# A change to a kernel

A Trainium2 kernel in Tile for eight cores. Each change is traced through the code before it is run; then its result is given, and at the end why.

## The inputs

From the reference program:

~~~python
kernel_name = 'mk_seq_postln_d1_jaxref_r4_554610'
~~~

The reference program's inputs, by name, type and shape, before any split over the cores:

~~~text
L0_attn_x: bfloat16 [1, 2048, 512]
L0_attn_w_qkv: bfloat16 [512, 1536]
L0_attn_w_out: bfloat16 [512, 512]
L0_attn_q_gain: bfloat16 [16]
L0_ffn_gate_w: bfloat16 [512, 8]
L0_ffn_w_gate: bfloat16 [8, 512, 352]
L0_ffn_w_up: bfloat16 [8, 512, 352]
L0_ffn_w_down: bfloat16 [8, 352, 512]
L0_ffn_sw_gate: bfloat16 [512, 704]
L0_ffn_sw_up: bfloat16 [512, 704]
L0_ffn_sw_down: bfloat16 [704, 512]
~~~

## The kernel

This version passes the check below.

~~~python
import numpy as np
import concourse.bass as bass
import concourse.tile as tile
from concourse import mybir
BF = mybir.dt.bfloat16
F32 = mybir.dt.float32
I32 = mybir.dt.int32
ACTF = mybir.ActivationFunctionType
ALU = mybir.AluOpType
AX = mybir.AxisListType
GROUPS = [list(range(8))]
S, D, NH, HD = 2048, 512, 16, 32
NT = S // 128
E, HE = 8, 352
GAIN_SAFE = 40.0
HT = 28
HID = 704 + E * HE
def input_shard_spec() -> dict[str, tuple]:
    return {}
def _rope_tables():
    half = HD // 2
    inv = np.float32(10000.0) ** (-np.arange(half, dtype=np.float32) / np.float32(half))
    theta = np.arange(S, dtype=np.float32)[:, None] * inv[None, :].astype(np.float32)
    c, s = np.cos(theta), np.sin(theta)
    a = np.concatenate([c, s], axis=1)
    b = np.concatenate([-s, c], axis=1)
    t = np.stack([a, b], axis=0).astype(np.float32)
    t = t.reshape(2, 4, 4, 128, HD).transpose(1, 3, 0, 2, 4)
    t = np.repeat(t[:, :, :, :, None, :], 2, axis=4)
    return np.ascontiguousarray(t.reshape(4, 128, 2, 256))
def _tile_units():
    bounds = [0, 704] + [704 + HE * (e + 1) for e in range(E)]
    res = []
    for t in range(HT):
        lo, hi = 128 * t, min(128 * (t + 1), HID)
        us = [(u, max(bounds[u], lo), min(bounds[u + 1], hi)) for u in range(E + 1)
              if max(bounds[u], lo) < min(bounds[u + 1], hi)]
        main = us[-1][0]
        pre = (us[0][0], us[0][2] - lo) if len(us) > 1 else None
        res.append((main, pre, hi - lo))
    return res
def kernel(tc: tile.TileContext, ins: dict, outs: list) -> None:
    nc = tc.nc
    x = ins["L0_attn_x"]
    w_qkv = ins["L0_attn_w_qkv"]
    w_out = ins["L0_attn_w_out"]
    q_gain = ins["L0_attn_q_gain"]
    gate_w = ins["L0_ffn_gate_w"]
    w_gate, w_up, w_down = ins["L0_ffn_w_gate"], ins["L0_ffn_w_up"], ins["L0_ffn_w_down"]
    sw_gate, sw_up, sw_down = ins["L0_ffn_sw_gate"], ins["L0_ffn_sw_up"], ins["L0_ffn_sw_down"]
    out = outs[0]
    rope_tab = nc.inline_tensor(_rope_tables(), name="rope_tab")
    from contextlib import ExitStack
    with ExitStack() as st:
        cp = st.enter_context(tc.tile_pool(name="const", bufs=1))
        wk = st.enter_context(tc.tile_pool(name="work", bufs=2))
        ps_y = st.enter_context(tc.tile_pool(name="ps_y", bufs=1, space=bass.MemoryType.PSUM))
        ps = st.enter_context(tc.tile_pool(name="ps", bufs=3, space=bass.MemoryType.PSUM))
        st_s = ExitStack()
        ps_s = st_s.enter_context(tc.tile_pool(name="ps_s", bufs=2, space=bass.MemoryType.PSUM))
        xT = [cp.tile([128, 4, 512], BF, name=f"xT{c}") for c in range(4)]
        wq = cp.tile([128, 4, 3, 64], BF, name="wq")
        gains = cp.tile([128, 2], BF, name="gains")
        gall = cp.tile([1, NH], BF, name="gall")
        tab = [cp.tile([128, 2, 256], F32, name=f"tab{c}") for c in range(4)]
        def load_x(c):
            nc.sync.dma_start_transpose(out=xT[c][:], in_=x[0, 512 * c:512 * (c + 1), :])
        load_x(0)
        apid = nc.scalar.partition_id()
        for j in range(3):
            nc.scalar.dma_start(
                out=wq[:, :, j, :],
                in_=w_qkv[:, bass.ds(apid * 64 + 512 * j, 64)].rearrange("(k p) n -> p k n", p=128))
        nc.scalar.dma_start(out=tab[0][:], in_=rope_tab[0])
        nc.scalar.dma_start(out=gains[:], in_=q_gain[bass.ds(apid * 2, 2)].partition_broadcast(128))
        load_x(1)
        pid = nc.sync.partition_id()
        nc.sync.dma_start(out=tab[1][:], in_=rope_tab[1])
        load_x(2)
        load_x(3)
        for c in range(2, 4):
            nc.sync.dma_start(out=tab[c][:], in_=rope_tab[c])
        nc.sync.dma_start(out=gall[:], in_=q_gain[:].unsqueeze(0))
        warm = cp.tile([128, 128], BF, name="warm")
        nc.vector.memset(warm[:], 0.0)
        pw = ps.tile([128, 4, 128], F32, tag="ps", name="pw")
        for i in range(42):
            nc.tensor.matmul(pw[:, i % 4, :], lhsT=warm[:], rhs=warm[:], start=True, stop=True)
        ident = cp.tile([128, 128], BF, name="ident")
        nc.gpsimd.memset(ident[:], 1.0)
        nc.gpsimd.affine_select(out=ident[:], in_=ident[:], pattern=[[-1, 128]], compare_op=ALU.is_equal,
                                fill=0.0, base=0, channel_multiplier=1)
        tri = cp.tile([128, 128], BF, name="tri")
        nc.gpsimd.memset(tri[:], 0.0)
        nc.gpsimd.affine_select(out=tri[:], in_=tri[:], pattern=[[1, 128]], compare_op=ALU.is_ge,
                                fill=-30000.0, base=0, channel_multiplier=-1)
        mhalf = cp.tile([128, 16], F32, name="mhalf")
        nc.gpsimd.memset(mhalf[:], -0.5)
        gf = cp.tile([128, 2], F32, name="gf")
        nc.vector.tensor_copy(gf[:], gains[:])
        g16 = cp.tile([128, 16], F32, name="g16")
        nc.vector.memset(g16[:], 1.0)
        nc.vector.tensor_copy(g16[:].rearrange("p (t q h) -> p t q h", q=2, h=2)[:, :, 0, :],
                              gf[:].unsqueeze(1).to_broadcast([128, 4, 2]))
        ngf = cp.tile([128, 2], F32, name="ngf")
        nc.vector.tensor_scalar(out=ngf[:], in0=gf[:], scalar1=-1.0, scalar2=None, op0=ALU.mult)
        negabs = cp.tile([128, 2], F32, name="negabs")
        nc.vector.tensor_tensor(out=negabs[:], in0=gf[:], in1=ngf[:], op=ALU.min)
        shift = cp.tile([128, NT, 2], BF, name="shift")
        nc.vector.tensor_copy(shift[:], negabs[:].unsqueeze(1).to_broadcast([128, NT, 2]))
        nat, qT, kT, va = [], [], [], []
        for c in range(4):
            n = cp.tile([128, 8, 128], BF, name=f"nat{c}")
            nc.gpsimd.memset(n[:].bitcast(I32), 0)
            nv = n[:].rearrange("p (t q) f -> p t q f", q=2)
            nc.gpsimd.memset(nv[:, :, 1, 32:33], 1.0)
            nc.gpsimd.memset(nv[:, :, 1, 96:97], 1.0)
            nat.append(n)
            qT.append(cp.tile([128, 512], BF, name=f"qT{c}"))
            kT.append(cp.tile([128, 512], BF, name=f"kT{c}"))
            v = cp.tile([128, 4, 2, 33], BF, name=f"va{c}")
            nc.gpsimd.memset(v[:, :, :, 32:33], 1.0)
            va.append(v)
        def prep(c, wide=None):
            if wide is None:
                pqk = ps.tile([128, 8, 2, 32], F32, tag="ps", name="pqk")[:]
                pv = ps.tile([128, 4, 64], F32, tag="ps", name="pv")[:]
            else:
                both = wide.tile([128, 2, 512], F32, tag="sT", name="pqkv")
                pqk = both[:, 0, :].rearrange("p (a b f) -> p a b f", a=8, b=2)
                pv = both[:, 1, 0:256].rearrange("p (t f) -> p t f", t=4)
            for t in range(4):
                for k in range(4):
                    nc.tensor.matmul(pqk[:, 2 * t:2 * t + 2].rearrange("p a b f -> p (a b f)"),
                                     lhsT=xT[c][:, k, 128 * t:128 * (t + 1)],
                                     rhs=wq[:, k, 0:2, :], start=(t == 0 and k == 0), stop=(t == 3 and k == 3),
                                     skip_group_check=True)
            for t in range(4):
                for k in range(4):
                    nc.tensor.matmul(pv[:, t, :], lhsT=xT[c][:, k, 128 * t:128 * (t + 1)], rhs=wq[:, k, 2, :],
                                     start=(t == 0 and k == 0), stop=(t == 3 and k == 3), skip_group_check=True)
            yield
            sq = wk.tile([128, 16, 32], F32, name="sq")
            qk_ = wk.tile([128, 8, 2, 32], F32, name="qk_")
            nc.scalar.copy(qk_[:], pqk)
            nc.scalar.activation(sq[:], qk_[:].rearrange("p a b f -> p (a b) f"), ACTF.Square)
            nc.scalar.copy(va[c][:, :, :, 0:32], pv.rearrange("p t (h f) -> p t h f", h=2))
            yield
            ra = wk.tile([128, 8, 32], F32, name="ra")
            rb = wk.tile([128, 8, 32], F32, name="rb")
            t1 = qk_[:, :, 0, 0:16].unsqueeze(2).to_broadcast([128, 8, 2, 16])
            t2 = qk_[:, :, 0, 16:32].unsqueeze(2).to_broadcast([128, 8, 2, 16])
            nc.vector.tensor_tensor(out=ra[:].rearrange("p a (b f) -> p a b f", b=2), in0=t1,
                                    in1=tab[c][:, 0].rearrange("p (a b f) -> p a b f", b=2, f=16), op=ALU.mult)
            nc.vector.tensor_tensor(out=rb[:].rearrange("p a (b f) -> p a b f", b=2), in0=t2,
                                    in1=tab[c][:, 1].rearrange("p (a b f) -> p a b f", b=2, f=16), op=ALU.mult)
            nv = nat[c][:].rearrange("p (t q) f -> p t q f", q=2)
            for h in range(2):
                nc.gpsimd.tensor_copy(nv[:, :, 0, 32 + 64 * h:33 + 64 * h], shift[:, 4 * c:4 * c + 4, h:h + 1])
            nc.gpsimd.tensor_tensor(out=ra[:], in0=ra[:], in1=rb[:], op=ALU.add)
            yield
            ss = wk.tile([128, 16], F32, name="ss")
            nc.vector.tensor_reduce(out=ss[:], in_=sq[:], axis=AX.X, op=ALU.add)
            nc.vector.tensor_scalar(out=ss[:], in0=ss[:], scalar1=1e-6, scalar2=None, op0=ALU.add)
            rn = wk.tile([128, 8, 2], F32, name="rn")
            rsqrt(rn[:].rearrange("p a h -> p (a h)"), ss[:], 16, g16[:])
            yield
            nc.vector.tensor_tensor(out=nat[c][:, :, 64:96], in0=qk_[:, :, 1, :],
                                    in1=rn[:, :, 1:2].to_broadcast([128, 8, 32]), op=ALU.mult)
            nc.vector.tensor_tensor(out=nat[c][:, :, 0:32], in0=ra[:],
                                    in1=rn[:, :, 0:1].to_broadcast([128, 8, 32]), op=ALU.mult)
            yield
            if wide is not None and c == 0:
                both2 = wide.tile([128, 2, 1024], BF, tag="sT", name="pq0")
                pq = [both2[:, j, 0:512] for j in range(2)]
            else:
                one = ps.tile([128, 2, 512], BF, tag="ps", name="pq")
                pq = [one[:, j, :] for j in range(2)]
            for j in (1, 0):
                for t in range(4):
                    nc.tensor.transpose(pq[j][:, 128 * t:128 * (t + 1)], nat[c][:, 2 * t + j, :], ident[:])
            yield
            (nc.scalar.copy if c == 0 else nc.vector.tensor_copy)(kT[c][:], pq[1])
            nc.vector.tensor_copy(qT[c][:], pq[0])
        def rsqrt(dst, src, n, scale):
            y = wk.tile([128, n], F32, name="rs_y")
            h = wk.tile([128, n], F32, name="rs_h")
            t = wk.tile([128, n], F32, name="rs_t")
            nc.vector.tensor_scalar(out=y[:].bitcast(I32), in0=src.bitcast(I32), scalar1=-0.5, scalar2=1597463007.0,
                                    op0=ALU.mult, op1=ALU.add)
            nc.vector.tensor_scalar(out=h[:], in0=src, scalar1=0.5, scalar2=None, op0=ALU.mult)
            ys = wk.tile([128, n], F32, name="rs_ys")
            for i in range(2):
                nc.vector.tensor_tensor(out=t[:], in0=y[:], in1=y[:], op=ALU.mult)
                nc.vector.tensor_tensor(out=t[:], in0=t[:], in1=h[:], op=ALU.mult)
                nc.vector.scalar_tensor_tensor(out=dst if i == 1 else y[:], in0=t[:], scalar=1.5,
                                               in1=ys[:] if i == 1 else y[:], op0=ALU.subtract, op1=ALU.mult)
                if i == 0:
                    nc.gpsimd.tensor_tensor(out=ys[:], in0=y[:], in1=scale, op=ALU.mult)
        def run(gen):
            for _ in gen:
                pass
        def true_max():
            nc.vector.memset(shift[:], 0.0)
            for c in range(4):
                run(prep(c))
            for t in range(NT):
                for h in range(2):
                    c = t // 4
                    mx = wk.tile([128, 4], F32, name="mx")
                    for b in range(c + 1):
                        n = 512 if b < c else 128 * (t % 4 + 1)
                        pS = ps.tile([128, 512], F32, tag="ps", name="pS")
                        r = slice(64 * h, 64 * h + 64)
                        nc.tensor.matmul(pS[:, 0:n], lhsT=qT[c][r, 128 * (t % 4):128 * (t % 4 + 1)],
                                         rhs=kT[b][r, 0:n], start=True, stop=True, tile_position=(64 * h, 0))
                        sS = wk.tile([128, 512], F32, name="sS", tag="hf", bufs=1)
                        nc.vector.tensor_copy(sS[:, 0:n], pS[:, 0:n])
                        if b == c:
                            nc.gpsimd.affine_select(out=sS[:, n - 128:n], in_=sS[:, n - 128:n], pattern=[[-1, 128]],
                                                    compare_op=ALU.is_ge, fill=-3.0e38, base=0, channel_multiplier=1)
                        nc.vector.tensor_reduce(out=mx[:, b:b + 1], in_=sS[:, 0:n], axis=AX.X, op=ALU.max)
                    m1 = wk.tile([128, 1], F32, name="m1")
                    nc.vector.tensor_reduce(out=m1[:], in_=mx[:, 0:c + 1], axis=AX.X, op=ALU.max)
                    nc.vector.tensor_scalar(out=shift[:, t, h:h + 1], in0=m1[:], scalar1=-1.0, scalar2=None, op0=ALU.mult)
        xo = [cp.tile([128, 512], BF, name=f"xo{i}") for i in range(2)]
        for i in range(2):
            nc.sync.dma_start(out=xo[i][:], in_=x[0, bass.ds(pid * 128 + 1024 * i, 128), :])
        wo = cp.tile([128, 4, 512], BF, name="wo")
        nc.sync.dma_start(out=wo[:], in_=w_out[:, :].rearrange("(k p) n -> p k n", p=128))
        gw = cp.tile([128, 4, E], BF, name="gw")
        nc.sync.dma_start(out=gw[:], in_=gate_w[:, :].rearrange("(k p) n -> p k n", p=128))
        wg = cp.tile([128, 4, 128 * HT], BF, name="wg")
        wu = cp.tile([128, 4, 128 * HT], BF, name="wu")
        wd = cp.tile([128, HT, 512], BF, name="wd")
        nc.gpsimd.memset(wg[:, :, HID:], 0.0)
        nc.gpsimd.memset(wu[:, :, HID:], 0.0)
        nc.gpsimd.memset(wd[64:128, HT - 1, :], 0.0)
        wdf = w_down[:, :, :].rearrange("e h d -> (e h) d")
        def load_gu(lo, n, g, u):
            for dst, src in ((wg, g), (wu, u)):
                for k in range(4):
                    nc.sync.dma_start(out=dst[:, k, lo:lo + n], in_=src[128 * k:128 * (k + 1), :])
        load_gu(0, 704, sw_gate, sw_up)
        for t in range(5):
            nc.sync.dma_start(out=wd[:, t, :], in_=sw_down[128 * t:128 * (t + 1), :])
        nc.sync.dma_start(out=wd[0:64, 5, :], in_=sw_down[640:704, :])
        nc.sync.dma_start(out=wd[64:128, 5, :], in_=wdf[0:64, :])
        td = 6
        for e in range(E):
            load_gu(704 + HE * e, HE, w_gate[e], w_up[e])
            while td < HT and 128 * td < 704 + HE * (e + 1):
                n = min(128, HID - 128 * td)
                nc.sync.dma_start(out=wd[0:n, td, :], in_=wdf[128 * td - 704:128 * td - 704 + n, :])
                td += 1
        ysend = [cp.tile([128, 8, 64], BF, name=f"ysend{i}") for i in range(2)]
        yrecv = [cp.tile([128, 8, 64], BF, name=f"yrecv{i}") for i in range(2)]
        def attn(c, ps_s):
            py = ps_y.tile([128, 4, 2, 33], F32, name="py")
            nk = 4 * c + 4
            sTs = {}
            def qk(kt):
                j = kt - 4 * c
                q0 = 128 * j if j > 0 else 0
                sT = ps_s.tile([128, 2, 512], F32, name="sT", tag="sT")
                for h in range(2):
                    r = slice(64 * h, 64 * h + 64)
                    nc.tensor.matmul(sT[:, h, q0:512], lhsT=kT[kt // 4][r, 128 * (kt % 4):128 * (kt % 4 + 1)],
                                     rhs=qT[c][r, q0:512], start=True, stop=True, tile_position=(64 * h, 0))
                if j >= 0:
                    for h in range(2):
                        nc.tensor.matmul(sT[:, h, q0:q0 + 128], lhsT=ident[:], rhs=tri[:], start=False, stop=True,
                                         skip_group_check=True)
                sTs[kt] = sT
            def pvmm(kt, pT):
                for s in range(max(kt - 4 * c, 0), 4):
                    for h in range(2):
                        nc.tensor.matmul(py[:, s, h, :], lhsT=pT[:, h, 128 * s:128 * (s + 1)],
                                         rhs=va[kt // 4][:, kt % 4, h, :],
                                         start=(kt == 0 and s == 0 and h == 0), stop=(kt == 4 * c + s),
                                         skip_group_check=True)
            qk(0)
            prev = None
            for kt in range(nk):
                j = kt - 4 * c
                q0 = 128 * j if j > 0 else 0
                if kt + 1 < nk:
                    qk(kt + 1)
                sT = sTs.pop(kt)
                pT = wk.tile([128, 2, 512], BF, name="pT", bufs=3)
                nc.scalar.activation(pT[:, :, q0:512], sT[:, :, q0:512], ACTF.Exp)
                if prev is not None:
                    pvmm(*prev)
                prev = (kt, pT)
                yield
            pvmm(*prev)
            yield
            rs = wk.tile([128, 8], F32, name="rs")
            pyf = py[:].rearrange("p s h f -> p (s h) f")
            nc.vector.reciprocal(rs[:], pyf[:, :, 32])
            o = 4 * (c % 2)
            nc.vector.tensor_tensor(
                out=ysend[c // 2][:, o:o + 4, :].rearrange("p s (h f) -> p (s h) f", h=2),
                in0=pyf[:, :, 0:32], in1=rs[:].unsqueeze(2).to_broadcast([128, 8, 32]), op=ALU.mult)
        def a2a(i):
            with tc.collective(replica_groups=GROUPS, shared_outs=[yrecv[i][:]], sems=1) as cc:
                inc = cc.remote_dma_broadcast_einops(yrecv[i][:], ysend[i][:], remote_sem=cc.sems[0],
                                                     rearrange="R p S f -> S p R f")
                cc.wait_inc(cc.sems[0], inc, acquire=[yrecv[i][:]])
        def ln_stats(src):
            stt = wk.tile([128, 6], F32, name="bnst")
            nc.vector.bn_stats(stt[:], src)
            mv = wk.tile([128, 2], F32, name="mv")
            nc.vector.bn_aggr(mv[:], stt[:])
            rstd = wk.tile([128, 1], F32, name="rstd")
            ve = wk.tile([128, 1], F32, name="ve")
            nc.vector.tensor_scalar(out=ve[:], in0=mv[:, 1:2], scalar1=1e-5, scalar2=None, op0=ALU.add)
            nc.gpsimd.tensor_tensor(out=rstd[:], in0=ve[:], in1=mhalf[:, 0:1], op=ALU.pow)
            return mv, rstd
        def ln_apply(dst, src, mv, rstd):
            nc.vector.tensor_scalar(out=dst, in0=src, scalar1=mv[:, 0:1], scalar2=rstd[:],
                                    op0=ALU.subtract, op1=ALU.mult)
        def transpose4(dst, src):
            p = ps.tile([128, 4, 128], BF, tag="ps", name="tp4")
            for k in range(4):
                nc.tensor.transpose(p[:, k, :], src[:, 128 * k:128 * (k + 1)], ident[:])
            nc.vector.tensor_copy(dst[:], p[:])
        outT = [cp.tile([128, 512], BF, name=f"o{i}") for i in range(2)]
        allb = cp.tile([128, 8, 512], BF, name="allb")
        allT = [allb, allb]
        hTs, hbs, hls, cbs = [None] * 2, [None] * 2, [None] * 2, [None] * 2
        def head(i, ps, pr_):
            yf = yrecv[i][:].rearrange("p r f -> p (r f)")
            pr = ps.tile([128, 512], F32, tag="ps", name="pr")
            nc.tensor.matmul(pr[:], lhsT=ident[:], rhs=xo[i][:], start=True, stop=False)
            yT = wk.tile([128, 4, 128], BF, name="yT", bufs=1)
            transpose4(yT, yf)
            yield
            for k in range(4):
                nc.tensor.matmul(pr[:], lhsT=yT[:, k, :], rhs=wo[:, k, :], start=False, stop=(k == 3))
            yield
            mv, rstd = ln_stats(pr[:])
            yield
            hb = wk.tile([128, 512], BF, name="hb")
            ln_apply(hb[:], pr[:], mv, rstd)
            hT = wk.tile([128, 4, 128], BF, name="hT")
            yield
            transpose4(hT, hb)
            hf = wk.tile([128, 512], F32, name="hf", tag="hf", bufs=1)
            ln_apply(hf[:], pr[:], mv, rstd)
            hl = wk.tile([128, 512], BF, name="hl")
            nc.gpsimd.tensor_tensor(out=hl[:], in0=hf[:], in1=hb[:], op=ALU.subtract)
            hTs[i], hbs[i], hls[i] = hT, hb, hl
            yield
            hlT = wk.tile([128, 4, 128], BF, name="hlT", bufs=1)
            ps = pr_
            transpose4(hlT, hl)
            pl = ps.tile([128, E], F32, tag="ps", name="pl")
            for k in range(4):
                nc.tensor.matmul(pl[:], lhsT=hT[:, k, :], rhs=gw[:, k, :], start=(k == 0), stop=False)
            for k in range(4):
                nc.tensor.matmul(pl[:], lhsT=hlT[:, k, :], rhs=gw[:, k, :], start=False, stop=(k == 3))
            yield
            m8 = wk.tile([128, 8], F32, name="m8")
            nc.vector.max(out=m8[:], in_=pl[:])
            lc = wk.tile([128, E], F32, name="lc")
            nc.vector.tensor_scalar(out=lc[:], in0=pl[:], scalar1=m8[:, 0:1], scalar2=None, op0=ALU.subtract)
            ex = wk.tile([128, E], F32, name="ex")
            sm = wk.tile([128, 1], F32, name="sm")
            nc.scalar.activation(ex[:], lc[:], ACTF.Exp, accum_out=sm[:])
            rc = wk.tile([128, 1], F32, name="rc")
            nc.vector.reciprocal(rc[:], sm[:])
            msk = wk.tile([128, E], F32, name="msk")
            nc.vector.tensor_scalar(out=msk[:], in0=pl[:], scalar1=m8[:, 1:2], scalar2=rc[:],
                                    op0=ALU.is_ge, op1=ALU.mult)
            comb = wk.tile([128, E], BF, name="comb")
            nc.vector.tensor_tensor(out=comb[:], in0=ex[:], in1=msk[:], op=ALU.mult)
            yield
            cb = wk.tile([128, E, 128], BF, name="cb")
            cbs[i] = cb
            for g in range(2):
                pc = ps.tile([128, 4, 128], F32, tag="ps", name="pc")
                for e in range(4):
                    nc.tensor.matmul(pc[:, e, :], lhsT=comb[:, 4 * g + e:4 * g + e + 1].to_broadcast([128, 128]),
                                     rhs=ident[:], start=(e == 0), stop=(e == 3), skip_group_check=True)
                nc.vector.tensor_copy(cb[:, 4 * g:4 * g + 4, :], pc[:])
                yield
        def ffn(i, ps, pool, tag):
            units = _tile_units()
            held, pfs = {}, []
            left = [HT // 2]
            def gu(b):
                hT = hTs[i]
                pgu = pool.tile([128, 2, 2, 128], F32, tag=tag, name="pgu")
                for u, w_ in enumerate((wg, wu)):
                    for m in range(2):
                        T = 2 * b + m
                        for k in range(4):
                            nc.tensor.matmul(pgu[:, u, m, :], lhsT=w_[:, k, 128 * T:128 * (T + 1)],
                                             rhs=hT[:, k, :], start=(u == 0 and m == 0 and k == 0), stop=(k == 3),
                                             skip_group_check=True)
                th = wk.tile([128, 2, 128], BF, name="th", bufs=3)
                a_ = wk.tile([128, 2, 128], F32, name="a_", bufs=3)
                au = wk.tile([128, 2, 128], BF, name="au", bufs=5)
                nc.scalar.activation(th[:], pgu[:, 0], ACTF.Tanh, scale=0.5)
                nc.vector.scalar_tensor_tensor(out=a_[:], in0=th[:], scalar=1.0, in1=pgu[:, 0],
                                               op0=ALU.add, op1=ALU.mult)
                nc.vector.scalar_tensor_tensor(out=au[:], in0=a_[:], scalar=0.5, in1=pgu[:, 1],
                                               op0=ALU.mult, op1=ALU.mult)
                held[b] = au
            def md(b):
                au = held.pop(b)
                e0, e1 = units[2 * b][0], units[2 * b + 1][0]
                if e1 == 0:
                    gT = au
                else:
                    cb = cbs[i]
                    gT = wk.tile([128, 2, 128], BF, name="gT", bufs=3)
                    if e0 == e1:
                        nc.vector.tensor_tensor(out=gT[:], in0=au[:], in1=cb[:, e0 - 1:e0, :].to_broadcast([128, 2, 128]),
                                                op=ALU.mult)
                    for m in range(2):
                        main, pre, _ = units[2 * b + m]
                        if e0 != e1:
                            if main == 0:
                                nc.vector.tensor_copy(gT[:, m, :], au[:, m, :])
                            else:
                                nc.vector.tensor_tensor(out=gT[:, m, :], in0=au[:, m, :], in1=cb[:, main - 1, :],
                                                        op=ALU.mult)
                        if pre is not None:
                            pe, n = pre
                            if pe == 0:
                                nc.vector.tensor_copy(gT[0:n, m, :], au[0:n, m, :])
                            else:
                                nc.vector.tensor_tensor(out=gT[0:n, m, :], in0=au[0:n, m, :], in1=cb[0:n, pe - 1, :],
                                                        op=ALU.mult)
                if not pfs:
                    pfs.append(ps.tile([128, 512], F32, tag="ps", name="pf"))
                    nc.tensor.matmul(pfs[0][:], lhsT=ident[:], rhs=hbs[i][:], start=True, stop=False)
                    nc.tensor.matmul(pfs[0][:], lhsT=ident[:], rhs=hls[i][:], start=False, stop=False)
                left[0] -= 1
                for m in range(2):
                    nc.tensor.matmul(pfs[0][:], lhsT=gT[:, m, :], rhs=wd[:, 2 * b + m, :],
                                     start=False, stop=(left[0] == 0 and m == 1))
            def fin():
                mv, rstd = ln_stats(pfs[0][:])
                ln_apply(outT[i][:], pfs[0][:], mv, rstd)
            return gu, md, fin
        def final(i):
            with tc.collective(replica_groups=GROUPS, shared_outs=[allT[i][:]], sems=1) as cc:
                inc = cc.remote_dma_broadcast_einops(allT[i][:], outT[i][:], remote_sem=cc.sems[0],
                                                     repeat="R p f -> S p R f")
                cc.wait_inc(cc.sems[0], inc, acquire=[allT[i][:]])
            nc.sync.dma_start(out=out[0, 1024 * i:1024 * (i + 1), :].rearrange("(r p) f -> p r f", p=128),
                              in_=allT[i][:])
        def pump(gen, n):
            for _ in range(n):
                next(gen, None)
        ET = mybir.EngineType
        with tc.manual_schedule(engines={ET.Pool, ET.PE}):
            p = [prep(0, ps_s), prep(1, ps_s), prep(2), prep(3)]
            a0, a1 = attn(0, ps_s), attn(1, ps_s)
            with tc.manual_schedule(engines={ET.Activation, ET.DVE}):
                for w in ("p0 p0 p1 p1 p0 p0 p0 p2 p2 p0 p1 p0 a0 p3 a0 p1 p1 a0 a0 p1 p2 a0 p1 p3 a1 a0 p2 p2 "
                          "a1 a1 p2 p3 p2 a1 a1 p3 p3 a1 a1 a1 a1 p3 a1 p3").split():
                    next((p if w[0] == "p" else (a0, a1))[int(w[1])], None)
            a2a(0)
            h0 = head(0, ps, ps)
            gu0, md0, fin0 = ffn(0, ps, ps, "ps")
            run_ = {4: ("h",), 5: ("h",), 6: ("h",), 7: ("h",), 8: ("h",), 9: (("g", 0),), 10: ("h",),
                    11: (("g", 1),), 12: (("m", 0),)}
            run3 = {0: ("h", "h"), 1: ("h", ("g", 2)), 2: (("m", 1),)}
            for n in range(3, 15):
                run3[n] = (("g", 3 + (n - 3) // 2),) if n % 2 else (("m", 2 + (n - 4) // 2),)
            def do(items, h, gu, md):
                for it in items:
                    if it == "h":
                        pump(h, 1)
                    else:
                        (gu if it[0] == "g" else md)(it[1])
            for n, _ in enumerate(attn(2, ps_s)):
                do(run_.get(n, ()), h0, gu0, md0)
            for n, _ in enumerate(attn(3, ps_s)):
                do(run3.get(n, ()), h0, gu0, md0)
            a2a(1)
            st_s.close()
            st_f = ExitStack()
            psf = st_f.enter_context(tc.tile_pool(name="psf", bufs=4, space=bass.MemoryType.PSUM, reuse_waits="tile"))
            h1 = head(1, psf, ps)
            gu1, md1, fin1 = ffn(1, psf, psf, "ps")
            do((("g", 9), ("m", 8), ("g", 10), ("m", 9)), h1, gu0, md0)
            pump(h1, 1)
            do((("g", 11),), h1, gu0, md0)
            pump(h1, 1)
            do((("m", 10), ("g", 12)), h1, gu0, md0)
            pump(h1, 2)
            do((("m", 11), ("g", 13), ("m", 12), ("m", 13)), h1, gu0, md0)
            pump(h1, 1)
            order = [0] + list(range(2, 14)) + [1]
            gu1(order[0])
            gu1(order[1])
            pump(h1, 1)
            gu1(order[2])
            pump(h1, 1)
            gu1(order[3])
            pump(h1, 9)
            fin0()
            final(0)
            for n, b in enumerate(order):
                md1(b)
                if n + 4 < len(order):
                    gu1(order[n + 4])
            fin1()
            final(1)
            st_f.close()
        ngall = cp.tile([1, NH], F32, name="ngall")
        nc.vector.tensor_scalar(out=ngall[:], in0=gall[:], scalar1=-1.0, scalar2=None, op0=ALU.mult)
        nc.vector.tensor_tensor(out=ngall[:], in0=ngall[:], in1=gall[:], op=ALU.max)
        gmax = cp.tile([1, 1], F32, name="gmax")
        nc.vector.tensor_reduce(out=gmax[:], in_=ngall[:], axis=AX.X, op=ALU.max)
        flag = cp.tile([1, 1], I32, name="flag")
        nc.vector.tensor_scalar(out=flag[:], in0=gmax[:], scalar1=GAIN_SAFE, scalar2=None, op0=ALU.is_gt)
        _, (unsafe,) = nc.values_load_multi_w_load_instructions(flag[0:1, 0:1], min_val=0, max_val=1)
        with tc.If(unsafe > 0):
            true_max()
            for c in range(4):
                run(prep(c))
            with tc.tile_pool(name="ps_s2", bufs=2, space=bass.MemoryType.PSUM) as ps_s2:
                for c in range(4):
                    run(attn(c, ps_s2))
            for i in range(2):
                a2a(i)
                run(head(i, ps, ps))
                gu, md, fin = ffn(i, ps, ps, "ps")
                for b in range(HT // 2):
                    gu(b)
                    md(b)
                fin()
                final(i)
~~~

## The check

Each version is built for the chip and then run in the instruction-level simulator with its race detector on. The run must end, and the outputs must be finite and agree with the reference within bounds. A version can fail by a data race, a semaphore race, a deadlock, NaN or inf, wrong values, a read of memory that it has not written, or a refusal by the build. The simulator fills memory that was never written with NaN and refuses most reads of bytes that still belong to an earlier tile. Tile gives a tile its slot at its first write; tiles of one tag take their slots in the order in which the code first writes them, while other ready work may be reordered; a deadlock over slots is found when the kernel is built.

## Change 1, to the kernel above

~~~diff
--- before.py
+++ after.py
@@ -26,8 +26,7 @@
     b = np.concatenate([-s, c], axis=1)
     t = np.stack([a, b], axis=0).astype(np.float32)
     t = t.reshape(2, 4, 4, 128, HD).transpose(1, 3, 0, 2, 4)
-    t = np.repeat(t[:, :, :, :, None, :], 2, axis=4)
-    return np.ascontiguousarray(t.reshape(4, 128, 2, 256))
+    return np.ascontiguousarray(t)
 def _tile_units():
     bounds = [0, 704] + [704 + HE * (e + 1) for e in range(E)]
     res = []
@@ -62,7 +61,7 @@
         wq = cp.tile([128, 4, 3, 64], BF, name="wq")
         gains = cp.tile([128, 2], BF, name="gains")
         gall = cp.tile([1, NH], BF, name="gall")
-        tab = [cp.tile([128, 2, 256], F32, name=f"tab{c}") for c in range(4)]
+        tab = [cp.tile([128, 2, 4, 32], F32, name=f"tab{c}") for c in range(4)]
         def load_x(c):
             nc.sync.dma_start_transpose(out=xT[c][:], in_=x[0, 512 * c:512 * (c + 1), :])
         load_x(0)
@@ -71,8 +70,8 @@
             nc.scalar.dma_start(
                 out=wq[:, :, j, :],
                 in_=w_qkv[:, bass.ds(apid * 64 + 512 * j, 64)].rearrange("(k p) n -> p k n", p=128))
-        nc.scalar.dma_start(out=tab[0][:], in_=rope_tab[0])
         nc.scalar.dma_start(out=gains[:], in_=q_gain[bass.ds(apid * 2, 2)].partition_broadcast(128))
+        nc.sync.dma_start(out=tab[0][:], in_=rope_tab[0])
         load_x(1)
         pid = nc.sync.partition_id()
         nc.sync.dma_start(out=tab[1][:], in_=rope_tab[1])
@@ -83,9 +82,11 @@
         nc.sync.dma_start(out=gall[:], in_=q_gain[:].unsqueeze(0))
         warm = cp.tile([128, 128], BF, name="warm")
         nc.vector.memset(warm[:], 0.0)
-        pw = ps.tile([128, 4, 128], F32, tag="ps", name="pw")
-        for i in range(42):
-            nc.tensor.matmul(pw[:, i % 4, :], lhsT=warm[:], rhs=warm[:], start=True, stop=True)
+        pw = ps_y.tile([128, 4, 128], F32, name="pw", tag="py")
+        def keep_warm(n):
+            for i in range(n):
+                nc.tensor.matmul(pw[:, i % 4, :], lhsT=warm[:], rhs=warm[:], start=True, stop=True)
+        keep_warm(42)
         ident = cp.tile([128, 128], BF, name="ident")
         nc.gpsimd.memset(ident[:], 1.0)
         nc.gpsimd.affine_select(out=ident[:], in_=ident[:], pattern=[[-1, 128]], compare_op=ALU.is_equal,
@@ -96,18 +97,6 @@
                                 fill=-30000.0, base=0, channel_multiplier=-1)
         mhalf = cp.tile([128, 16], F32, name="mhalf")
         nc.gpsimd.memset(mhalf[:], -0.5)
-        gf = cp.tile([128, 2], F32, name="gf")
-        nc.vector.tensor_copy(gf[:], gains[:])
-        g16 = cp.tile([128, 16], F32, name="g16")
-        nc.vector.memset(g16[:], 1.0)
-        nc.vector.tensor_copy(g16[:].rearrange("p (t q h) -> p t q h", q=2, h=2)[:, :, 0, :],
-                              gf[:].unsqueeze(1).to_broadcast([128, 4, 2]))
-        ngf = cp.tile([128, 2], F32, name="ngf")
-        nc.vector.tensor_scalar(out=ngf[:], in0=gf[:], scalar1=-1.0, scalar2=None, op0=ALU.mult)
-        negabs = cp.tile([128, 2], F32, name="negabs")
-        nc.vector.tensor_tensor(out=negabs[:], in0=gf[:], in1=ngf[:], op=ALU.min)
-        shift = cp.tile([128, NT, 2], BF, name="shift")
-        nc.vector.tensor_copy(shift[:], negabs[:].unsqueeze(1).to_broadcast([128, NT, 2]))
         nat, qT, kT, va = [], [], [], []
         for c in range(4):
             n = cp.tile([128, 8, 128], BF, name=f"nat{c}")
@@ -121,14 +110,26 @@
             v = cp.tile([128, 4, 2, 33], BF, name=f"va{c}")
             nc.gpsimd.memset(v[:, :, :, 32:33], 1.0)
             va.append(v)
+        gf = cp.tile([128, 2], F32, name="gf")
+        nc.gpsimd.tensor_copy(gf[:], gains[:])
+        g16 = cp.tile([128, 16], F32, name="g16")
+        nc.gpsimd.memset(g16[:], 1.0)
+        nc.gpsimd.tensor_copy(g16[:].rearrange("p (t q h) -> p t q h", q=2, h=2)[:, :, 0, :],
+                              gf[:].unsqueeze(1).to_broadcast([128, 4, 2]))
+        ngf = cp.tile([128, 2], F32, name="ngf")
+        nc.gpsimd.tensor_scalar(out=ngf[:], in0=gf[:], scalar1=-1.0, scalar2=None, op0=ALU.mult)
+        negabs = cp.tile([128, 2], F32, name="negabs")
+        nc.gpsimd.tensor_tensor(out=negabs[:], in0=gf[:], in1=ngf[:], op=ALU.min)
+        shift = cp.tile([128, NT, 2], BF, name="shift")
+        nc.gpsimd.tensor_copy(shift[:], negabs[:].unsqueeze(1).to_broadcast([128, NT, 2]))
         def prep(c, wide=None):
             if wide is None:
                 pqk = ps.tile([128, 8, 2, 32], F32, tag="ps", name="pqk")[:]
                 pv = ps.tile([128, 4, 64], F32, tag="ps", name="pv")[:]
             else:
-                both = wide.tile([128, 2, 512], F32, tag="sT", name="pqkv")
-                pqk = both[:, 0, :].rearrange("p (a b f) -> p a b f", a=8, b=2)
-                pv = both[:, 1, 0:256].rearrange("p (t f) -> p t f", t=4)
+                pqk = wide.tile([128, 2, 512], F32, tag="sT", name="pqkv")[:, 0, :].rearrange(
+                    "p (a b f) -> p a b f", a=8, b=2)
+                pv = ps.tile([128, 4, 64], F32, tag="ps", name="pv")[:]
             for t in range(4):
                 for k in range(4):
                     nc.tensor.matmul(pqk[:, 2 * t:2 * t + 2].rearrange("p a b f -> p (a b f)"),
@@ -148,12 +149,13 @@
             yield
             ra = wk.tile([128, 8, 32], F32, name="ra")
             rb = wk.tile([128, 8, 32], F32, name="rb")
-            t1 = qk_[:, :, 0, 0:16].unsqueeze(2).to_broadcast([128, 8, 2, 16])
-            t2 = qk_[:, :, 0, 16:32].unsqueeze(2).to_broadcast([128, 8, 2, 16])
-            nc.vector.tensor_tensor(out=ra[:].rearrange("p a (b f) -> p a b f", b=2), in0=t1,
-                                    in1=tab[c][:, 0].rearrange("p (a b f) -> p a b f", b=2, f=16), op=ALU.mult)
-            nc.vector.tensor_tensor(out=rb[:].rearrange("p a (b f) -> p a b f", b=2), in0=t2,
-                                    in1=tab[c][:, 1].rearrange("p (a b f) -> p a b f", b=2, f=16), op=ALU.mult)
+            for dst, half in ((ra, 0), (rb, 1)):
+                nc.vector.tensor_tensor(
+                    out=dst[:].rearrange("p (t q) (b f) -> p t q b f", q=2, b=2),
+                    in0=qk_[:, :, 0, 16 * half:16 * half + 16].rearrange("p (t q) f -> p t q f", q=2).unsqueeze(3)
+                    .to_broadcast([128, 4, 2, 2, 16]),
+                    in1=tab[c][:, half].rearrange("p t (b f) -> p t b f", b=2).unsqueeze(2)
+                    .to_broadcast([128, 4, 2, 2, 16]), op=ALU.mult)
             nv = nat[c][:].rearrange("p (t q) f -> p t q f", q=2)
             for h in range(2):
                 nc.gpsimd.tensor_copy(nv[:, :, 0, 32 + 64 * h:33 + 64 * h], shift[:, 4 * c:4 * c + 4, h:h + 1])
@@ -171,8 +173,8 @@
                                     in1=rn[:, :, 0:1].to_broadcast([128, 8, 32]), op=ALU.mult)
             yield
             if wide is not None and c == 0:
-                both2 = wide.tile([128, 2, 1024], BF, tag="sT", name="pq0")
-                pq = [both2[:, j, 0:512] for j in range(2)]
+                pq = [ps.tile([128, 512], BF, tag="ps", name="pqq")[:],
+                      wide.tile([128, 2, 1024], BF, tag="sT", name="pqk0")[:, 0, 0:512]]
             else:
                 one = ps.tile([128, 2, 512], BF, tag="ps", name="pq")
                 pq = [one[:, j, :] for j in range(2)]
@@ -256,7 +258,7 @@
         ysend = [cp.tile([128, 8, 64], BF, name=f"ysend{i}") for i in range(2)]
         yrecv = [cp.tile([128, 8, 64], BF, name=f"yrecv{i}") for i in range(2)]
         def attn(c, ps_s):
-            py = ps_y.tile([128, 4, 2, 33], F32, name="py")
+            py = ps_y.tile([128, 4, 2, 33], F32, name="py", tag="py")
             nk = 4 * c + 4
             sTs = {}
             def qk(kt):
@@ -459,11 +461,21 @@
         ET = mybir.EngineType
         with tc.manual_schedule(engines={ET.Pool, ET.PE}):
             p = [prep(0, ps_s), prep(1, ps_s), prep(2), prep(3)]
-            a0, a1 = attn(0, ps_s), attn(1, ps_s)
+            at = [attn(0, ps_s), attn(1, ps_s), attn(2, ps_s), attn(3, ps_s)]
             with tc.manual_schedule(engines={ET.Activation, ET.DVE}):
-                for w in ("p0 p0 p1 p1 p0 p0 p0 p2 p2 p0 p1 p0 a0 p3 a0 p1 p1 a0 a0 p1 p2 a0 p1 p3 a1 a0 p2 p2 "
-                          "a1 a1 p2 p3 p2 a1 a1 p3 p3 a1 a1 a1 a1 p3 a1 p3").split():
-                    next((p if w[0] == "p" else (a0, a1))[int(w[1])], None)
+                for w in ("p0 p0 w15 p1 p1 p0 p0 p0 w8 p2 p2 p0 w10 p1 p0 a0 p3 a0 p1 p1 a0 a0 p1 p2 a0 p1 p3 a0 a1 p2 "
+                          "p2 a1 a1 a1 p2 p3 a1 p2 p3 p3 a1 a1 a1 a1 a1 a2 p3 p3").split():
+                    if w[0] == "w":
+                        keep_warm(int(w[1:]))
+                    else:
+                        next((p if w[0] == "p" else at)[int(w[1])], None)
+                ngall = cp.tile([1, NH], F32, name="ngall")
+                nc.vector.tensor_scalar(out=ngall[:], in0=gall[:], scalar1=-1.0, scalar2=None, op0=ALU.mult)
+                nc.vector.tensor_tensor(out=ngall[:], in0=ngall[:], in1=gall[:], op=ALU.max)
+                gmax = cp.tile([1, 1], F32, name="gmax")
+                nc.vector.tensor_reduce(out=gmax[:], in_=ngall[:], axis=AX.X, op=ALU.max)
+                flag = cp.tile([1, 1], I32, name="flag")
+                nc.vector.tensor_scalar(out=flag[:], in0=gmax[:], scalar1=GAIN_SAFE, scalar2=None, op0=ALU.is_gt)
             a2a(0)
             h0 = head(0, ps, ps)
             gu0, md0, fin0 = ffn(0, ps, ps, "ps")
@@ -478,9 +490,9 @@
                         pump(h, 1)
                     else:
                         (gu if it[0] == "g" else md)(it[1])
-            for n, _ in enumerate(attn(2, ps_s)):
+            for n, _ in enumerate(at[2], 1):
                 do(run_.get(n, ()), h0, gu0, md0)
-            for n, _ in enumerate(attn(3, ps_s)):
+            for n, _ in enumerate(at[3]):
                 do(run3.get(n, ()), h0, gu0, md0)
             a2a(1)
             st_s.close()
@@ -513,13 +525,6 @@
             fin1()
             final(1)
             st_f.close()
-        ngall = cp.tile([1, NH], F32, name="ngall")
-        nc.vector.tensor_scalar(out=ngall[:], in0=gall[:], scalar1=-1.0, scalar2=None, op0=ALU.mult)
-        nc.vector.tensor_tensor(out=ngall[:], in0=ngall[:], in1=gall[:], op=ALU.max)
-        gmax = cp.tile([1, 1], F32, name="gmax")
-        nc.vector.tensor_reduce(out=gmax[:], in_=ngall[:], axis=AX.X, op=ALU.max)
-        flag = cp.tile([1, 1], I32, name="flag")
-        nc.vector.tensor_scalar(out=flag[:], in0=gmax[:], scalar1=GAIN_SAFE, scalar2=None, op0=ALU.is_gt)
         _, (unsafe,) = nc.values_load_multi_w_load_instructions(flag[0:1, 0:1], min_val=0, max_val=1)
         with tc.If(unsafe > 0):
             true_max()
~~~

### Trace

1. Hunks, in order.
 - `_rope_tables`: drops the `np.repeat` and the flattening; returns shape (4,128,2,4,32).
 - `tab`: becomes [128,2,4,32] F32, 1024 B per partition instead of 2048.
 - `tab[0]` load moves from the scalar queue to the sync queue.
 - `pw` moves from tag `ps` (3 slots) to `ps_y` tag `py` (1 slot); `keep_warm(n)` is added.
 - The `gf`, `g16`, `ngf`, `negabs`, `shift` chain moves from Vector to GpSimd, after the `nat`/`va` memsets.
 - `prep` with `wide`: `pqk` stays on an `sT` tile, `pv` goes to tag `ps`.
 - RoPE multiplies: five-dimensional views with a broadcast table.
 - `pq` for c == 0: q half on a `ps` tile, k half on an `sT` tile.
 - `py` gets an explicit tag.
 - Schedule string: new order, `w` tokens, list `at`, one step of `a2`; the flag arithmetic moves inside.
 - The `enumerate(at[2], 1)` and `enumerate(at[3])` loops; the old flag block is deleted.

2. Table contents. The stacked array (2,2048,32) becomes (2,4,4,128,32) and is transposed to (4,128,2,4,32): chunk, partition, a/b, t, feature. `rope_tab[c]` is [128,2,4,32] and equals the shape of `tab[c]`. The old flat index was (t q f) with q a repeat. The new multiply restores q by `.unsqueeze(2).to_broadcast([128, 4, 2, 2, 16])`, so element (t,q,b,f) reads table feature 16b+f at t. In the old code a = 2t+q with the same table row for both q. Values agree.

3. First multiply operand. `qk_[:, :, 0, 16 * half:16 * half + 16]` has a = 2t+q split as (t q), then broadcasts over b. For half 0 this is the old `t1`, for half 1 the old `t2`, with destinations `ra` and `rb`. Agreement is exact.

4. Are five-dimensional views legal for `tensor_tensor`? The Trainium skill's page on DVE scalar operands names a layout of three 3-D patterns for this instruction, and the SBUF page says partitions come from dim 0 and later dims are element steps. Free dims are four as written. Steps in elements:
 - output: 64,32,16,1 with counts 4,2,2,16, one contiguous run of 256;
 - in0: 128,64,0,1; t and q merge to step 64 count 8, leaving [64,8],[0,2],[1,16];
 - in1: 32,0,16,1; b and f merge to step 1 count 32, leaving [32,4],[0,2],[1,32].

 Each fits three free dims after merging, and each streams 256 elements in the same order. Whether the builder merges each operand by itself is not shown in the printed lines. This remains a refusal risk, not a finding.

5. PSUM total. `ps_y` holds max(2048, 1056) B, one bank; `ps` three banks; `ps_s` two slots of 4096 B, four banks. The sum is eight, the limit. `psf` opens after `st_s.close()` as before.

6. Can `pw` and `py` block each other in the single `py` slot? Writes to `pw` are `keep_warm(42)`, then w15, w8, w10. The first `a0` comes after w10, and its first step only runs `qk(0)`, `qk(1)` and the exp. The first write of `py` is `pvmm` in the second `a0` step. So every `pw` write precedes it on PE, and no later line touches `pw`. The first `py` matmul has `start=True` over all 128 partitions; by the PSUM page it clears the bank's bits over the quadrants written, so leftover warm data is overwritten, not added to.

7. Token counts. `prep` needs 7 steps: p0 has 2+3+1+1 = 7; p1 has 2+1+2+1+1 = 7; p2 has 2+1+2+1+1 = 7; p3 has 1+1+1+2+2 = 7. `attn(0)` needs 4+1+1 = 6, and a0 occurs 6 times. `attn(1)` needs 8+1+1 = 10, and a1 occurs 1+3+1+5 = 10 times. a2 occurs once.

8. Producers before consumers: p0's seventh step precedes the first a0; p1's seventh precedes the first a1 (`a0 p1 p3 a0 a1`); p2's seventh precedes a2. a2's first step reads `kT[0]` and `qT[2]`, both written.

9. Slots of `sT` (2). Order: #1 pqkv of p0, #2 pqkv of p1, #3 pqk0, #4 and #5 from a0's first step. #3 needs #1, read in p0 step 2. #4 needs #2, read in p1 step 2. #5 needs #3, read by `nc.scalar.copy` in p0 step 7, before a0. Later `sT` tiles alternate with their exps: #6 in a0's second step needs #4, whose exp was in the first. No cycle.

10. Slots of `ps` (3). #1 pv0, #2 pv1, #3 pqk2, #4 pv2, #5 pqq, #6 pqk3, #7 pv3, #8 pq1, #9 pq2, #10 pq3. #4 needs #1 (p0 step 2, earlier). #5 needs #2 (p1 step 2, earlier). #6 and #7 need #3 and #4 (p2 step 2, earlier). #8 needs #5, freed at p0 step 7. #9 needs #6, read at p3 step 2, which precedes p2 step 6. #10 needs #7, same step. It closes.

11. Work tiles with two slots. `qk_` of p2 (step 2) needs `qk_` of p0, last read in p0 step 5: the string has three p0 before w8 and p2, so it is done. p3 step 2 needs p1 step 5, already listed. `ra` of p2 step 3 and p3 step 3 need p0 and p1 step 5, also done. `pT` has three slots with at most two pending products. The `py` of a1 is first written at its second step, after a0's sixth read the old one; the `py` of a2 is first written in the later loop, after a1's tenth.

12. GpSimd chain. `gf` reads `gains` (SBUF, loaded by DMA); all operands are SBUF, none PSUM, which the skill forbids for this engine. Each output is lane-local, so no core reads another core's partitions. `shift` is written before `prep` reads it. `g16` feeds `scale` in `rsqrt`, and its memset precedes the strided copy. The engine's acceptance of `min` and of `tensor_scalar` is not refuted by the Trainium skill.

13. Sync queue and flag. `tab[0]` is written on sync before the p0 step 3 read; Tile supplies the waits. `gall` is loaded before the moved Vector ops, so `ngall` in the fixed DVE order waits on a DMA that depends on nothing later. `flag` keeps its own `const` tile until `values_load`.

14. Loop index. a2 yields 13 times, indices 0 to 12; index 0 was consumed in the string, so `enumerate(at[2], 1)` gives 1 to 12. `run_` keys 4 to 12 fire as before. `a2a(0)` follows a1's finish, so `ysend[0]` is complete. `st_s.close()` comes after a3's last step.

15. Weighing. No ordering, slot or value fault is found. The riskiest new access is the five-dimensional multiply, closed on values by `.to_broadcast([128, 4, 2, 2, 16])` on both inputs and on shape by merging to three free dims; a refusal there is the main remaining way to fail, and a slot deadlock is next. The forecast is a pass.

Verdict before the run: it passes the check (chance of passing: 83 in 100).

### Result

The version was refused by the build.

~~~text
AssertionError: tensor_tensor on nc.gpsimd: min with in0 dt.float32, in1 dt.float32 and out dt.float32 has no Pool-engine datapath: with a floating-point out the Pool engine runs only pow, or add, subtract and mult on floating-point inputs (neuron-cc: NCC_IBIR766 "the Pool engine only supports pow/add/subtract/mult for float TensorTensor", or NCC_IXCG966 / NCC_IXCG083 when in0 is a 32- or 64-bit integer); use nc.vector.tensor_tensor
~~~

## Trying a fix

The message refuses a `tensor_tensor` on `nc.gpsimd` with `min`, where `in0`, `in1` and `out` are all float32: with a floating-point output the Pool engine runs only pow, add, subtract and mult. The only such call is the one that writes `negabs`, whose inputs `gf` and `ngf` are F32. The change set it off by moving that line from `nc.vector` to `nc.gpsimd` with the rest of the gain chain. Step 12 had left the acceptance of `min` open. The other printed Pool `tensor_tensor` calls use add, mult, subtract or pow. A repair can compute the same minimum on an engine that has it. Vector did so before the change, and the message names it. The chain's other lines are not what the message refuses, so they stay on Pool.

~~~diff
--- before.py
+++ after.py
@@ -120,5 +120,5 @@
         nc.gpsimd.tensor_scalar(out=ngf[:], in0=gf[:], scalar1=-1.0, scalar2=None, op0=ALU.mult)
         negabs = cp.tile([128, 2], F32, name="negabs")
-        nc.gpsimd.tensor_tensor(out=negabs[:], in0=gf[:], in1=ngf[:], op=ALU.min)
+        nc.vector.tensor_tensor(out=negabs[:], in0=gf[:], in1=ngf[:], op=ALU.min)
         shift = cp.tile([128, NT, 2], BF, name="shift")
         nc.gpsimd.tensor_copy(shift[:], negabs[:].unsqueeze(1).to_broadcast([128, NT, 2]))
~~~

Vector accepted this exact minimum in the passing kernel. Tile orders it after the Pool write of `ngf` and orders the Pool write of `shift` after it. Both crossings precede the manual schedule, and no tile or slot is added, so they close no cycle. The main risk is a second fault that the refusal hid: the five-dimensional RoPE views come later in the build. The slot and token counts of the new schedule close, so a pass is likelier. Chance of passing: 80 in 100.

The patched version passed the check.

The run confirms that the minimum on Vector passes with the rest of Pool's gain chain in place, and no second fault appeared; the patched version was not run on a chip. The patch cures the fault. It gives up one line of the move to Pool, so the chain now crosses from Pool to Vector and back. Moving the line that writes `ngf` to Vector as well was another place to mend, not tested here.

## Why change 1 failed

The rule that decides the case comes from the message: which operations a float `tensor_tensor` may use depends on the engine that runs it, and Pool's short list leaves this one out. Before the change the whole gain chain stood on `nc.vector`, which has the operation, so the engine choice itself protected the line.

On a chip. The build refuses this version, so no program exists and nothing reaches a chip.

The trace in hindsight. Step 12 went wrong. It closed with "The engine's acceptance of `min` and of `tensor_scalar` is not refuted by the Trainium skill", so the absence of a rule was taken as acceptance, although each operation moved to a new engine needed a positive ground.

The printed code gave a warning: every `nc.gpsimd.tensor_tensor` in the passing kernel uses `ALU.add`, `ALU.mult`, `ALU.subtract` or `ALU.pow`, while the `tensor_tensor` calls with `ALU.min` and `ALU.max` are on `nc.vector`. That pattern does not prove the rule, but it marked `min` as the one `tensor_tensor` operation of the moved chain with no precedent on `nc.gpsimd`. The doubt about `tensor_scalar` was harmless: the patched version keeps it on `nc.gpsimd`.

Step 15 then ranked the five-dimensional multiply as the main refusal risk. The patched version leaves that multiply in place and passes, so it was no fault. The slot and token counts of steps 7 and 9 to 11 hold when recounted.

To carry over. When a `tensor_tensor` is put on `nc.gpsimd`, moved there or newly written, check its `op` against what the Pool engine runs for a floating-point output: pow, or add, subtract and mult on floating-point inputs.
